# A change to a kernel

A Trainium2 kernel in Tile for eight cores. Each change is traced through the code before it is run; then its result is given, and at the end why.

## The inputs

From the reference program:

~~~python
kernel_name = 'mk_xattn_ffn_d1_seqx_r4_360664'
~~~

The reference program's inputs, by name, type and shape, before any split over the cores:

~~~text
x: bfloat16 [4, 512, 512]
ctx_1024: bfloat16 [4, 512, 256]
L0_xattn_Wq: bfloat16 [512, 512]
L0_xattn_bq: bfloat16 [512]
L0_xattn_Wk: bfloat16 [256, 512]
L0_xattn_bk: bfloat16 [512]
L0_xattn_Wv: bfloat16 [256, 512]
L0_xattn_bv: bfloat16 [512]
L0_xattn_Wkv_dca: bfloat16 [256, 1024]
L0_xattn_bkv_dca: bfloat16 [1024]
L0_xattn_qn_w: bfloat16 [32]
L0_xattn_qn_b: bfloat16 [32]
L0_xattn_kn_w: bfloat16 [32]
L0_xattn_kn_b: bfloat16 [32]
L0_xattn_kn_dca_w: bfloat16 [32]
L0_xattn_kn_dca_b: bfloat16 [32]
L0_xattn_Wo: bfloat16 [512, 512]
L0_xattn_bo: bfloat16 [512]
L0_ffn_Wr: bfloat16 [512, 7]
L0_ffn_br: bfloat16 [7]
L0_ffn_gate_bias: bfloat16 [7]
L0_ffn_Wup: bfloat16 [7, 512, 512]
L0_ffn_bup: bfloat16 [7, 512]
L0_ffn_Wgate: bfloat16 [7, 512, 512]
L0_ffn_bgate: bfloat16 [7, 512]
L0_ffn_Wdown: bfloat16 [7, 512, 512]
L0_ffn_bdown: bfloat16 [7, 512]
L0_ffn_Wsu: bfloat16 [512, 512]
L0_ffn_bsu: bfloat16 [512]
L0_ffn_Wsg: bfloat16 [512, 512]
L0_ffn_bsg: bfloat16 [512]
L0_ffn_Wsd: bfloat16 [512, 512]
L0_ffn_bsd: bfloat16 [512]
~~~

## The kernel

This version passes the check below. Parts that the changes do not touch are left out, as marked.

~~~python
import contextlib
import numpy as np
import ml_dtypes
import concourse.bass as bass
from concourse.libnrt import PhysicalAddress, TRN2_NUM_CORES_PER_NODE, get_dma_mask_from_physical, logical_to_physical_core_id
import concourse.tile as tile
from concourse import mybir
BF = mybir.dt.bfloat16
F32 = mybir.dt.float32
# ... lines 10 to 16 stand in the diff
        "ctx_1024": (("core_a", "core_b"), None, None),
    }
def _consts():
    p = np.arange(128)
    t = np.zeros((128, C_END), np.float32)
    t[:, C_ID:C_ID + 128] = np.eye(128)
    same = (p[:, None] // 32) == (p[None, :] // 32)
    t[:, C_CEN:C_CEN + 128] = np.eye(128) - same / 32.0
# ... lines 25 to 46 stand in the diff
                                         "bdown", "Wsu", "bsu", "Wsg", "bsg", "Wsd", "bsd")}
    with (
        tc.sbuf_pool(name="wts", bufs=1) as wp,
        tc.sbuf_pool(name="acts", bufs=1) as ap,
        tc.sbuf_pool(name="work", bufs=3) as kp,
        tc.psum_pool(name="ps", bufs=1) as pp,
    ):
        pre = tc.sbuf_pool(name="pre", bufs=1)
        pq = pre.__enter__()
        def big(dt=F32):
            return pp.tile([128, 2, 512], dt, name="big", tag="big", bufs=2)
        def one(shape=(128, 512), dt=F32):
            return pp.tile(list(shape), dt, name="one", tag="one", bufs=4)
        ubuf = [ap.tile([128, 4, 128], BF, name=f"ub{i}") for i in range(2)]
        sbuf = [ap.tile([128, 4, 128], BF, name=f"sb{i}") for i in range(2)]
        wz = ap.tile([128, 512], BF, name="wz")
        nc.vector.memset(wz[:], 0.0)
        wps = one()
        for _ in range(10):
            nc.tensor.matmul(wps[:], wz[:, 0:128], wz[:], start=True, stop=True)
        x_sb = ap.tile([128, 2, 512], BF, name="x_sb")
        y_sb = pq.tile([128, 4, 256], BF, name="y_sb")
        cst = wp.tile([128, C_EARLY], BF, name="cst")
        cst2 = wp.tile([128, C_END - C_EARLY], BF, name="cst2")
        wkv = wp.tile([128, 2, 1024], BF, name="wkv")
# ... lines 72 to 78 stand in the diff
        bd = wp.tile([8, 512], BF, name="bd")
        bo_row = wp.tile([1, 512], BF, name="bo_row")
        wr = wp.tile([128, 4, 16], BF, name="wr")
        rbr = wp.tile([2, 16], BF, name="rbr")
        kt = lambda a: a.rearrange("(k p) d -> p k d", p=128)
        bk_v = W["bk"].rearrange("(g hh two d) -> two g hh d", g=2, hh=4, two=2)
        bv_v = W["bv"].rearrange("(g hh two d) -> two g hh d", g=2, hh=4, two=2)
        nc.vector.memset(wr[:], 0.0)
        nc.vector.memset(rbr[:], 0.0)
        nc.vector.memset(rbr[0:1, 15:16], -3.0e38)
        big_loads = []
        def load(eng, out_ap, in_ap, behind=3):
            d = eng.dma_start(out=out_ap, in_=in_ap)
            if len(big_loads) >= behind:
                dep(tc, d, big_loads[-behind], True)
            big_loads.append(d)
        load(nc.sync, x_sb[:], x_rows(ins["x"]), 9)
        load(nc.scalar, cst[:], cst_d[:, 0:C_EARLY], 9)
        load(nc.sync, y_sb[:], kt(ins["ctx_1024"][0]), 9)
        for i in range(2):
            nc.gpsimd.dma_start(out=rows[4 + 2 * i:6 + 2 * i, :].rearrange("g (hh d) -> g hh d", hh=4),
                                in_=(bk_v, bv_v)[i][0])
# ... lines 101 to 115 stand in the diff
            nc.gpsimd.dma_start(out=rows2[2 * i:2 * i + 2, :].rearrange("g (hh d) -> g hh d", hh=4), in_=v[1])
        nc.gpsimd.dma_start(out=rows2[4:8, :], in_=W["bkv_dca"][512:1024].rearrange("(g p) -> g p", p=128))
        nc.gpsimd.dma_start(out=bo_row[:], in_=W["bo"].unsqueeze(0))
        nc.gpsimd.dma_start(out=wr[:, :, 0:7], in_=F["Wr"].rearrange("(k p) e -> p k e", p=128))
        for o, b in ((0, "br"), (8, "br")):
            nc.gpsimd.dma_start(out=rbr[0:1, o:o + 7], in_=F[b].unsqueeze(0))
        nc.gpsimd.dma_start(out=rbr[1:2, 8:15], in_=F["gate_bias"].unsqueeze(0))
        nc.gpsimd.dma_start(out=frows[0:28, :], in_=F["bup"].rearrange("e (g p) -> (e g) p", p=128))
# ... lines 124 to 127 left out
        nc.gpsimd.dma_start(out=bd[7:8, :], in_=F["bsd"].unsqueeze(0))
        wall = [wp.tile([128, 8, 4, 512], BF, name=f"wall{j}") for j in range(3)]
        wu, wg, wdn = [[w[:, (e + 7) % 8] for e in range(8)] for w in wall]
        names = [("Wsu", "Wsg", "Wsd", 7)] + [("Wup", "Wgate", "Wdown", e) for e in range(7)]
        for cols in ((0, 1), (2,)):
            for nms in names:
                e = nms[3]
                for j in cols:
                    load(nc.sync, wall[j][:, e], kt(F[nms[j]] if e == 7 else F[nms[j]][e]))
        ident = cst[:, C_ID:C_ID + 128]
        cen = cst[:, C_CEN:C_CEN + 128]
# ... lines 139 to 159 stand in the diff
            nc.vector.bn_aggr(out=out2[:, 0:2], in_=st[:])
            nc.scalar.activation(out=out2[:, 2:3], in_=out2[:, 1:2], func=AF.Ln, bias=eps_ap)
            return nc.scalar.activation(out=out2[:, 3:4], in_=out2[:, 2:3], func=AF.Exp, scale=-0.5)
        yt = pq.tile([128, 2, 512], BF, name="yt")
        xnt = pq.tile([128, 4, 256], BF, name="xnt")
        s4s = []
        for t in range(2):
            s4 = kp.tile([128, 4], F32, name="s4")
            ln_stats(x_sb[:, t, :], eps[:, 0:1], s4)
            s4s.append(s4)
        for k in range(2):
            ps = one((128, 512), BF)
            for t in range(4):
                nc.tensor.transpose(ps[:, t * 128:(t + 1) * 128], y_sb[:, t, k * 128:(k + 1) * 128], ident)
            (nc.vector.tensor_copy if k else nc.scalar.copy)(out=yt[:, k, :], in_=ps[:])
        for t in range(2):
            s4 = s4s[t]
            xn = kp.tile([128, 512], BF, name="xn")
            ap_ins = nc.vector.tensor_scalar(out=xn[:], in0=x_sb[:, t, :], scalar1=s4[:, 0:1], scalar2=s4[:, 3:4],
                                             op0=OP.subtract, op1=OP.mult)
            ps = one((128, 4, 128), BF)
            for k in range(4):
                nc.tensor.transpose(ps[:, k, :], xn[:, k * 128:(k + 1) * 128], ident)
            nc.vector.tensor_copy(out=xnt[:, :, t * 128:(t + 1) * 128], in_=ps[:])
        rt = wp.tile([128, 12], F32, name="rt")
        ps = one((128, 12), BF)
        nc.tensor.transpose(ps[:], rows[:], ident[0:12, 0:12])
        nc.vector.tensor_copy(out=rt[:], in_=ps[:])
        bk_m = [rt[:, 4 + g:5 + g] for g in range(4)]
        wkv_h = wkv[:].rearrange("p k (h two d) -> p k h two d", two=2, d=32)
# ... lines 190 to 309 stand in the diff
        mask = ap.tile([128, 2, 8], BF, name="mask")
# ... lines 311 to 363 stand in the diff
            pa = pas[t]
            s4 = kp.tile([128, 4], F32, name="s4")
            ln_stats(pa[:], eps[:, 0:1], s4)
            for half in range(2):
                hs = slice(half * 256, (half + 1) * 256)
# ... lines 369 to 374 stand in the diff
            nc.vector.tensor_copy(out=xt2[:, :, t * 128:(t + 1) * 128], in_=ps[:])
        lok = ap.tile([128, 1], BF, name="lok")
# ... lines 377 to 389 stand in the diff
            pcs = pgc[:, 16:40].rearrange("p (a e) -> p a e", a=3)
            nc.tensor.matmul(pg, ones[0:2, :], rbr[:], start=True, stop=False)
            for k in range(4):
                nc.tensor.matmul(pg, xt2[:, k, t * 128:(t + 1) * 128], wr[:, k, :], start=False, stop=(k == 3))
            gt = kp.tile([128, 16], F32, name="gt")
            m8 = kp.tile([128, 8], F32, name="m8")
            mk = kp.tile([128, 8], F32, name="mk")
            zz = kp.tile([128, 8], F32, name="zz")
            sm = kp.tile([128, 3], F32, name="sm")
            nc.vector.tensor_copy(out=gt[:], in_=pg)
            nc.vector.max(out=m8[:], in_=gt[:, 8:16])
            nc.vector.tensor_scalar(out=mask[:, t, :], in0=gt[:, 8:16], scalar1=m8[:, 1:2], scalar2=None, op0=OP.is_ge)
            if t == 0:
                nc.tensor.matmul(pcs[:, 0, :], tri, mask[:, 0, :], start=True, stop=True)
            else:
                nc.tensor.matmul(pcs[:, 1, :], ones, mask[:, 0, :], start=True, stop=False)
                nc.tensor.matmul(pcs[:, 1, :], tri, mask[:, 1, :], start=False, stop=True)
                nc.tensor.matmul(pcs[:, 2, 7:8], ones, lok[:], start=True, stop=True)
                nc.tensor.matmul(pcs[:, 2, 0:7], ones, mask[:, 0, 0:7], start=True, stop=False)
                nc.tensor.matmul(pcs[:, 2, 0:7], ones, mask[:, 1, 0:7], start=False, stop=True)
            nc.vector.tensor_tensor(out=posm[:, t, :], in0=pcs[:, t, :], in1=mask[:, t, :], op=OP.mult)
            if t == 1:
                nc.vector.tensor_scalar(out=cnt[:, 0:7], in0=pcs[:, 2, 0:7], scalar1=1.0, scalar2=128.0, op0=OP.max,
                                        op1=OP.min)
                okc = kp.tile([128, 1], F32, name="okc")
                nc.vector.reduce_max(out=okc[:], in_=pcs[:, 2, 0:7], axis=AX.X)
                last_cnt[0] = nc.vector.scalar_tensor_tensor(out=cnt[:, 7:8], in0=okc[:], scalar=128.0, in1=pcs[:, 2, 7:8],
                                               op0=OP.is_le, op1=OP.mult)
            nc.vector.tensor_scalar(out=mk[:], in0=gt[:, 8:16], scalar1=m8[:, 1:2], scalar2=1.0, op0=OP.is_ge,
                                    op1=OP.subtract)
            nc.vector.scalar_tensor_tensor(out=zz[:], in0=mk[:], scalar=1e30, in1=gt[:, 0:8], op0=OP.mult, op1=OP.add)
            nc.vector.reduce_max(out=sm[:, 2:3], in_=zz[:], axis=AX.X, negate=True)
            ex = nc.scalar.activation(out=zz[:], in_=zz[:], func=AF.Exp, bias=sm[:, 2:3], accum_out=sm[:, 0:1])
            nc.vector.reciprocal(out=sm[:, 1:2], in_=sm[:, 0:1])
            nc.vector.tensor_scalar(out=prob[:, t, 0:7], in0=zz[:, 0:7], scalar1=sm[:, 1:2], scalar2=None, op0=OP.mult)
            nc.gpsimd.tensor_copy(out=pb[:, t, 0:7], in_=prob[:, t, 0:7])
            return ex
        def router_t(t):
            ps = one((8, 128), BF)
            nc.tensor.transpose(ps[:], pb[:, t, :], ident)
# ... lines 430 to 433 left out
        def up0(t):
            pu = one((128, 4, 128))
# ... lines 436 to 439 left out
            with tc.issue_after(last_cnt[0].ins) if t else contextlib.nullcontext():
                nc.vector.tensor_tensor(out=us[:, t], in0=pu[:],
                                        in1=frt[:, 28:32].unsqueeze(2).to_broadcast([128, 4, 128]), op=OP.add)
        def gate0(t, past=False):
            sl = kp.tile([128, 4, 128], BF, name="sl0")
            ph = one((128, 4, 128))
            for i in range(4):
                for k in range(4):
                    nc.tensor.matmul(ph[:, i, :], wg[0][:, k, i * 128:(i + 1) * 128], us[:, t, k, :],
                                     start=(k == 0), stop=(k == 3))
            with tc.issue_after(last_exp.ins) if not past else contextlib.nullcontext():
                for i in range(4):
                    nc.scalar.activation(out=sl[:, i, :], in_=ph[:, i, :], func=AF.Silu, bias=frt[:, 60 + i:61 + i])
            return nc.gpsimd.tensor_mul(out=gs[:, :, t * 128:(t + 1) * 128], in0=sl[:], in1=us[:, t])
        frt = wp.tile([128, 64], F32, name="frt")
        def biases():
# ... lines 456 to 502 stand in the diff
                            mybir.EngineType.Pool, mybir.EngineType.SP], min_val=0,
            max_val=128, skip_runtime_bounds_check_because="clamped to 1..128, or to 0..128, when it is written")
        *ns, fast = ns
        regs_of = {}
        for eng, name in ((nc.tensor, "pe"), (nc.vector, "dve"), (nc.scalar, "act")):
            regs = [eng.shape_register(i) for i in range(7)]
            shapes = [[(1, n)] for n in ns]
            if name == "act":
# ... lines 511 to 513 left out
                eng.move_shape(regs[i:i + 4], shapes[i:i + 4])
            regs_of[name] = regs
        def sized(name, e, f, aps, kw):
            r = regs_of[name][e - 1]
            return f(**{k: a.shape_from_register(r) for k, a in aps.items()}, **kw)
        def exact_attention(xp):
            parts = ((0, 496), (496, 512))
            tm = xp.tile([128, 2, 512], BF, name="xtm")
# ... lines 522 to 529 stand in the diff
                    in1=cst[:, bass.ds(hh + C_B, 1)].unsqueeze(2).to_broadcast([128, 1, 128]), op=OP.mult)
                s = one()
                nc.tensor.matmul(s[:], qm[:], kT[:, bass.ds(g, 1), :], start=True, stop=True)
                mx = xp.tile([128, 2], F32, name="xmx")
                nl = xp.tile([128, 2], F32, name="xnl")
                p = xp.tile([128, 512], BF, name="xp")
                sc = 32 * float(32 ** -0.5)
                for j, (lo, hi) in enumerate(parts):
                    nc.vector.reduce_max(out=mx[:, j:j + 1], in_=s[:, lo:hi], axis=AX.X)
                nc.vector.tensor_scalar(out=mx[:], in0=mx[:], scalar1=-sc, scalar2=None, op0=OP.mult)
                for j, (lo, hi) in enumerate(parts):
                    nc.scalar.activation(out=p[:, lo:hi], in_=s[:, lo:hi], func=AF.Exp, scale=sc,
                                         bias=mx[:, j:j + 1], accum_out=nl[:, j:j + 1])
                nc.vector.reciprocal(out=nl[:], in_=nl[:])
                for j, (lo, hi) in enumerate(parts):
                    nc.vector.tensor_scalar(out=p[:, lo:hi], in0=p[:, lo:hi], scalar1=nl[:, j:j + 1], scalar2=None,
                                            op0=OP.mult)
                ps = one((128, 4, 128), BF)
                for kt in range(4):
                    nc.tensor.transpose(ps[:, kt, :], p[:, kt * 128:(kt + 1) * 128], ident)
                pT = xp.tile([128, 4, 128], BF, name="xpT")
                nc.vector.tensor_copy(out=pT[:], in_=ps[:])
                po = one((128, 32))
                for j, v in enumerate(vh):
                    nc.tensor.matmul(po[:], pT[:, min(j, 3), :], v, start=(j == 0), stop=(j == 4))
                nc.vector.tensor_copy(out=tm[:].rearrange("p t d -> p (t d)")[:, bass.ds(i * 32, 32)], in_=po[:])
            for t in range(2):
                pc = one((128, 4, 128))
                for g in range(4):
                    nc.tensor.matmul(pc[:, g, :], tm[:, t, g * 128:(g + 1) * 128], ident, start=True, stop=True)
                nc.vector.tensor_tensor(out=ctxt[:, t], in0=pc[:],
                                        in1=bvt[:].unsqueeze(2).to_broadcast([128, 4, 128]), op=OP.add)
                residual(t)
                for g in range(4):
                    project(t, g)
        def exact_ffn(xp):
            for t in range(2):
                acc = one()
                nc.tensor.matmul(acc[:], probT[:, t * 128:(t + 1) * 128], bd[:], start=True, stop=True)
                nc.vector.tensor_tensor(out=x1[:, t, :], in0=acc[:], in1=x1[:, t, :], op=OP.add)
            with tc.For_i(0, 8) as e:
# ... lines 571 to 573 left out
                for w, src, dst, col in ((wall[0], xt2, u, 0), (wall[1], u, h, 32)):
                    ph = big()
                    pv = ph[:].rearrange("p a (b n) -> p (a b) n", b=2)
                    for i in range(4):
                        for k in range(4):
                            nc.tensor.matmul(pv[:, i, :], w[:, bass.ds(e, 1), k, i * 128:(i + 1) * 128], src[:, k, :],
                                             start=(k == 0), stop=(k == 3))
                    nc.vector.tensor_tensor(out=dst[:], in0=pv, in1=frt[:, bass.ds(col + 4 * e, 4)].unsqueeze(
                        2).to_broadcast([128, 4, 256]), op=OP.add)
                nc.scalar.activation(out=s[:], in_=h[:], func=AF.Silu)
                nc.vector.tensor_mul(out=s[:], in0=s[:], in1=u[:])
                for t in range(2):
                    acc = one()
                    for k in range(4):
                        nc.tensor.matmul(acc[:], s[:, k, t * 128:(t + 1) * 128], wall[2][:, bass.ds(e, 1), k, :],
                                         start=(k == 0), stop=(k == 3))
                    nc.vector.scalar_tensor_tensor(out=x1[:, t, :], in0=acc[:], scalar=prob[:, t, bass.ds(e, 1)],
                                                   in1=x1[:, t, :], op0=OP.mult, op1=OP.add)
            for a in (posm, prob, pb, probT, us, gs):
                nc.vector.memset(a[:], 0.0)
        up0(1)
        pre.__exit__(None, None, None)
        with tc.If(fast < 128, name="exact"):
            with tc.sbuf_pool(name="exact", bufs=1) as xp:
# ... lines 598 to 603 stand in the diff
                exact_ffn(xp)
        junk = wp.tile([1, 1], F32, name="junk")
        to_silu = nc.scalar.activation(out=junk[:], in_=posm[0:1, 0, 0:1], func=AF.Silu)
        ffn = tc.sbuf_pool(name="ffn", bufs=2, reuse_waits="tile")
        fp = ffn.__enter__()
        selTs, gTs, sels = {}, {}, {}
        xbuf = [fp.tile([128, 4, 128], BF, name=f"xb{i}", bufs=1) for i in range(2)]
        pss = fp.tile([128, 8], F32, name="pss", bufs=1)
        def gather(e):
            sel = fp.tile([128, 2, 128], BF, name=f"sel{e}", bufs=1)
            for t in range(2):
                nc.vector.tensor_scalar(out=sel[:, t, :], in0=iota, scalar1=posm[:, t, e - 1:e], scalar2=None,
                                        op0=OP.is_equal)
            px = one((128, 4, 128))
# ... lines 618 to 626 left out
        def back(e):
            sel = sels[e]
            px = big()
            for t in range(2):
                nc.tensor.matmul(px[:, 0, t * 128:(t + 1) * 128], sel[:, t, :], ident, start=True, stop=True)
            for t in range(2):
                nc.tensor.matmul(px[:, 0, 256:257], sel[:, t, :], pb[:, t, e - 1:e], start=(t == 0), stop=(t == 1))
            selT = fp.tile([128, 2, 128], BF, name=f"selT{e}", bufs=1)
            nc.scalar.copy(out=selT[:].rearrange("p t n -> p (t n)"), in_=px[:, 0, 0:256])
            nc.vector.tensor_copy(out=pss[:, e:e + 1], in_=px[:, 0, 256:257])
            selTs[e] = selT
        def up(e):
            col = 4 * (e - 1)
            pu = one((128, 4, 128))
# ... lines 641 to 644 left out
            for i in range(4):
                sized("dve", e, nc.vector.tensor_scalar, dict(out=ubuf[e % 2][:, i, :], in0=pu[:, i, :]),
                      dict(scalar1=frt[:, col + i:col + i + 1], scalar2=None, op0=OP.add))
        def gate(e):
            col = 32 + 4 * (e - 1)
            ph = one((128, 4, 128))
# ... lines 651 to 654 left out
            if True:
                for i in range(4):
                    sized("act", e, nc.scalar.activation, dict(out=sbuf[e % 2][:, i, :], in_=ph[:, i, :]),
                          dict(func=AF.Silu, bias=frt[:, col + i:col + i + 1]))
            gT = fp.tile([128, 4, 128], BF, name=f"gT{e}", bufs=1)
# ... lines 660 to 675 left out
        mine = [ap.tile(s, BF, name=f"mine{i}") for i, s in enumerate(shapes)]
        every = [fp.tile([128, 7, s[1] * 256], BF, name=f"every{i}", bufs=1) for i, s in enumerate(shapes)]
# ... lines 678 to 680 left out
        def base(acc, t, c, first):
            cs = slice(c * 256, (c + 1) * 256)
            ts = slice(t * 128, (t + 1) * 128)
            nc.tensor.matmul(acc, probT[:, ts], bd[:, cs], start=first, stop=False, skip_group_check=True)
            for k in range(4):
                nc.tensor.matmul(acc, gs[:, k, ts], wdn[0][:, k, cs], start=False, stop=False, skip_group_check=True)
        def down(e0, c):
            es = [e for e in (e0, e0 + 1) if e < 8]
            pe = big()
            for i, e in enumerate(es):
# ... lines 691 to 693 left out
            eo = fp.tile([128, 512], BF, name="eo", bufs=4)
            for i, e in enumerate(es):
                dst, src = eo[:, i * 256:(i + 1) * 256], pe[:, 0, i * 256:(i + 1) * 256]
                if i == 0:
                    nc.scalar.mul(out=dst, in_=src, mul=pss[:, e:e + 1])
                else:
                    nc.vector.tensor_scalar(out=dst, in0=src, scalar1=pss[:, e:e + 1], scalar2=None, op0=OP.mult)
            return [(e, eo[:, i * 256:(i + 1) * 256]) for i, e in enumerate(es)]
        def scatter(acc, t, eos):
            for e, eo in eos:
                nc.tensor.matmul(acc, selTs[e][:, t, :], eo, start=False, stop=(e == 7), skip_group_check=True)
        acc = one((128, 2, 256))
# ... lines 706 to 714 left out
        accs = [one((128, 256)) for _ in range(2)]
# ... lines 716 to 718 left out
        nc.vector.tensor_tensor(out=mine[0][:], in0=acc[:], in1=x1[:, :, 0:256], op=OP.add)
# ... lines 720 to 723 left out
        for t in range(2):
            scatter(accs[t][:], t, eos)
            nc.vector.tensor_tensor(out=mine[1 + t][:, 0, :], in0=accs[t][:], in1=x1[:, t, 256:512], op=OP.add)
# ... lines 727 to 739 left out
        for i, (ts, cs) in enumerate(((slice(0, 2), slice(0, 256)), (slice(0, 1), slice(256, 512)),
                                      (slice(1, 2), slice(256, 512)))):
# ... lines 742 to 755 left out
def _ap(h):
    return h[tuple(slice(None) for _ in h.shape)]
~~~

## The check

Each version is built for the chip and then run in the instruction-level simulator with its race detector on. The run must end, and the outputs must be finite and agree with the reference within bounds. A version can fail by a data race, a semaphore race, a deadlock, NaN or inf, wrong values, a read of memory that it has not written, or a refusal by the build. The simulator fills memory that was never written with NaN and refuses most reads of bytes that still belong to an earlier tile. Tile gives a tile its slot at its first write; tiles of one tag take their slots in the order in which the code first writes them, while other ready work may be reordered; a deadlock over slots is found when the kernel is built.

## Change 1, to the kernel above

~~~diff
--- before.py
+++ after.py
@@ -10,7 +10,7 @@
 AF = mybir.ActivationFunctionType
 OP = mybir.AluOpType
 AX = mybir.AxisListType
-C_ID, C_CEN, C_B, C_MASK, C_EARLY, C_TRI, C_ONE, C_IOTA, C_END = 0, 128, 256, 272, 274, 274, 402, 530, 658
+C_ID, C_CEN, C_B, C_EARLY, C_MASK, C_TRI, C_ONE, C_IOTA, C_END = 0, 128, 256, 260, 260, 324, 452, 580, 708
 def input_shard_spec():
     return {
         "x": (("core_a", "core_b"), "hbm", None),
@@ -25,22 +25,15 @@
     t[:, C_TRI:C_TRI + 128] = p[:, None] <= p[None, :]
     t[:, C_ONE:C_ONE + 128] = 1.0
     t[:, C_IOTA:C_IOTA + 128] = p[None, :] + 1
-    for g in range(2):
-        for h in range(8):
-            t[:, C_B + g * 8 + h] = ((p // 32 + 4 * g) == h) / 32.0
-    t[:, C_MASK] = p < 112
-    t[:, C_MASK + 1] = p >= 112
-    e = np.zeros((8, 256), np.float32)
-    for g in range(2):
-        for m in range(128):
-            e[4 * g + m // 32, g * 128 + m] = 1.0
-    return t.astype(ml_dtypes.bfloat16), e.astype(ml_dtypes.bfloat16)
+    for h in range(4):
+        t[:, C_B + h] = (p // 32 == h) / 32.0
+    t[:, C_MASK:C_MASK + 32] = (p < 112)[:, None]
+    t[:, C_MASK + 32:C_MASK + 64] = (p >= 112)[:, None]
+    return t.astype(ml_dtypes.bfloat16)
 def kernel(tc, ins, outs):
     nc = tc.nc
     out = outs[0]
-    cst_np, exp_np = _consts()
-    cst_d = nc.inline_tensor(cst_np, name="cst_tab")
-    exp_d = nc.inline_tensor(exp_np, name="exp_tab")
+    cst_d = nc.inline_tensor(_consts(), name="cst_tab")
     W = {k: _ap(ins["L0_xattn_" + k]) for k in ("Wq", "bq", "Wk", "bk", "Wv", "bv", "Wkv_dca", "bkv_dca",
                                           "qn_w", "qn_b", "kn_w", "kn_dca_w", "Wo", "bo")}
     F = {k: _ap(ins["L0_ffn_" + k]) for k in ("Wr", "br", "gate_bias", "Wup", "bup", "Wgate", "bgate", "Wdown",
@@ -72,7 +65,6 @@
         wd = wp.tile([128, 2, 1024], BF, name="wd")
         wq = wp.tile([128, 4, 512], BF, name="wq")
         wo = wp.tile([128, 4, 512], BF, name="wo")
-        etab = pq.tile([8, 256], BF, name="etab")
         rows = wp.tile([12, 128], BF, name="rows")
         rows2 = wp.tile([12, 128], BF, name="rows2")
         frows = wp.tile([64, 128], BF, name="frows")
@@ -101,15 +93,15 @@
         nc.gpsimd.dma_start(out=rows[8:12, :], in_=W["bkv_dca"][0:512].rearrange("(g p) -> g p", p=128))
         nc.gpsimd.dma_start(out=rows[0:4, :], in_=W["bq"].rearrange("(g p) -> g p", p=128))
         load(nc.scalar, wkv[:, :, 0:512], kt(W["Wk"]), 9)
-        load(nc.sync, wq[:], kt(W["Wq"]), 9)
+        load(nc.sync, wq[:, :, 0:256], kt(W["Wq"][:, 0:256]), 9)
         load(nc.scalar, wd[:, :, 0:512], kt(W["Wkv_dca"][:, 0:512]), 9)
         nc.scalar.preload_act_table_set("natural_log_exp_and_others")
-        load(nc.sync, wkv[:, :, 512:1024], kt(W["Wv"]), 4)
-        nc.gpsimd.dma_start(out=etab[:], in_=exp_d[:, :])
         for i, b in ((8, "qn_b"), (9, "kn_w"), (10, "kn_dca_w"), (11, "qn_w")):
             nc.gpsimd.dma_start(out=rows2[i:i + 1, :].rearrange("a (r d) -> a r d", r=4),
                                 in_=W[b].unsqueeze(0).unsqueeze(0).to_broadcast([1, 4, 32]))
-        load(nc.sync, wd[:, :, 512:1024], kt(W["Wkv_dca"][:, 512:1024]), 4)
+        load(nc.sync, wkv[:, :, 512:1024], kt(W["Wv"]), 9)
+        load(nc.sync, wd[:, :, 512:1024], kt(W["Wkv_dca"][:, 512:1024]), 5)
+        load(nc.sync, wq[:, :, 256:512], kt(W["Wq"][:, 256:512]), 4)
         load(nc.sync, cst2[:], cst_d[:, C_EARLY:C_END], 4)
         load(nc.sync, wo[:], kt(W["Wo"]), 4)
         for i, v in enumerate((bk_v, bv_v)):
@@ -139,21 +131,16 @@
         tri = cst2[:, C_TRI - C_EARLY:C_TRI - C_EARLY + 128]
         ones = cst2[:, C_ONE - C_EARLY:C_ONE - C_EARLY + 128]
         iota = cst2[:, C_IOTA - C_EARLY:C_IOTA - C_EARLY + 128]
-        cmask = cst[:, C_MASK:C_MASK + 2]
+        cmask = cst2[:, C_MASK - C_EARLY:C_MASK - C_EARLY + 64].rearrange("p (m c) -> p m c", m=2)
         eps = wp.tile([128, 2], F32, name="eps")
         nc.vector.memset(eps[:, 0:1], 1e-5)
         nc.vector.memset(eps[:, 1:2], 1e-6)
-        ym3 = pq.tile([128, 2, 128], BF, name="ym3")
-        yd3 = pq.tile([128, 2, 128], BF, name="yd3")
-        nc.vector.memset(ym3[:], 0.0)
-        nc.vector.memset(yd3[:], 0.0)
         prob = ap.tile([128, 2, 8], F32, name="prob")
         pb = ap.tile([128, 2, 8], BF, name="pb")
         nc.vector.memset(prob[:], 1.0)
         nc.vector.memset(pb[:], 1.0)
-        v012 = ap.tile([128, 3, 16, 33], BF, name="v012")
-        v3 = ap.tile([128, 16, 66], BF, name="v3")
-        nc.vector.memset(v012[:, :, :, 32:33], 1.0)
+        v012 = ap.tile([128, 3, 16, 32], BF, name="v012")
+        v3 = ap.tile([128, 2, 16, 32], BF, name="v3")
         def ln_stats(src, eps_ap, out2):
             st = kp.tile([128, 6], F32, name="st")
             nc.vector.bn_stats(out=st[:], in_=src)
@@ -190,120 +177,115 @@
         wk = pq.tile([128, 2, 512], BF, name="wk")
         with tc.issue_after(ap_ins.ins):
             for half in range(2):
-                nc.vector.tensor_copy(
+                (nc.gpsimd if half else nc.vector).tensor_copy(
                     out=wk[:, :, half * 256:(half + 1) * 256].rearrange("p k (h d) -> p k h d", d=32),
                     in_=wkv_h[:, :, half * 8:(half + 1) * 8, 0, :])
-        rawk = pq.tile([128, 4, 512], BF, name="rawk")
-        rawq = pq.tile([128, 4, 256], BF, name="rawq")
-        ck = pq.tile([128, 4, 512], BF, name="ck")
-        cq = pq.tile([128, 4, 256], BF, name="cq")
-        sqk = pq.tile([128, 4, 512], BF, name="sqk")
-        sqq = pq.tile([128, 4, 256], BF, name="sqq")
+        raw = pq.tile([128, 4, 768], BF, name="raw")
+        ckq = pq.tile([128, 4, 768], BF, name="ckq")
+        sq = pq.tile([128, 4, 768], BF, name="sq")
         kT = ap.tile([128, 4, 512], BF, name="kT")
         qT = ap.tile([128, 4, 256], BF, name="qT")
-        nc.vector.tensor_copy(out=ym3[:, :, 0:112], in_=yt[:, :, 384:496])
-        nc.vector.tensor_copy(out=yd3[:, :, 112:128], in_=yt[:, :, 496:512])
-        nc.vector.tensor_copy(out=v3[:, :, 32:33], in_=cmask[:, 0:1].unsqueeze(1).to_broadcast([128, 16, 1]))
-        nc.vector.tensor_copy(out=v3[:, :, 65:66], in_=cmask[:, 1:2].unsqueeze(1).to_broadcast([128, 16, 1]))
         def raw_k(g, act):
-            sl = slice(g * 128, (g + 1) * 128)
             ps = one()
             for k in range(2):
-                nc.tensor.matmul(ps[:, 0:496], wk[:, k, sl], yt[:, k, 0:496], start=(k == 0), stop=(k == 1))
+                nc.tensor.matmul(ps[:, 0:496], wk[:, k, g * 128:(g + 1) * 128], yt[:, k, 0:496], start=(k == 0),
+                                 stop=(k == 1))
             if act:
-                nc.scalar.activation(out=rawk[:, g, 0:496], in_=ps[:, 0:496], func=AF.Identity, bias=bk_m[g])
+                nc.scalar.activation(out=raw[:, g, 0:496], in_=ps[:, 0:496], func=AF.Identity, bias=bk_m[g])
             else:
-                nc.vector.tensor_scalar(out=rawk[:, g, 0:496], in0=ps[:, 0:496], scalar1=bk_m[g], scalar2=None,
+                nc.vector.tensor_scalar(out=raw[:, g, 0:496], in0=ps[:, 0:496], scalar1=bk_m[g], scalar2=None,
                                         op0=OP.add)
-        def raw_q(half):
-            ps = one((128, 2, 256))
-            for i in range(2):
-                g = 2 * half + i
-                for k in range(4):
-                    nc.tensor.matmul(ps[:, i, :], wq[:, k, g * 128:(g + 1) * 128], xnt[:, k, :], start=(k == 0),
-                                     stop=(k == 3))
-            nc.vector.tensor_tensor(out=rawq[:, 2 * half:2 * half + 2, :], in0=ps[:],
-                                    in1=rt[:, 2 * half:2 * half + 2].unsqueeze(2).to_broadcast([128, 2, 256]),
-                                    op=OP.add)
+        def raw_q(g):
+            ps = one((128, 256))
+            for k in range(4):
+                nc.tensor.matmul(ps[:], wq[:, k, g * 128:(g + 1) * 128], xnt[:, k, :], start=(k == 0), stop=(k == 3))
+            nc.vector.tensor_scalar(out=raw[:, g, 512:768], in0=ps[:], scalar1=rt[:, g:g + 1], scalar2=None,
+                                    op0=OP.add)
         def raw_dca():
             ps = one((128, 4, 16))
             for g in range(4):
                 for k in range(2):
                     nc.tensor.matmul(ps[:, g, :], wd[:, k, g * 128:(g + 1) * 128], yt[:, k, 496:512],
                                      start=(k == 0), stop=(k == 1))
-            nc.vector.tensor_tensor(out=rawk[:, :, 496:512], in0=ps[:],
+            nc.vector.tensor_tensor(out=raw[:, :, 496:512], in0=ps[:],
                                     in1=rt[:, 8:12].unsqueeze(2).to_broadcast([128, 4, 16]), op=OP.add)
-        def center_k(half):
-            hs = slice(2 * half, 2 * half + 2)
-            psc = big()
-            for i in range(2):
-                nc.tensor.matmul(psc[:, i, :], cen, rawk[:, 2 * half + i, :], start=True, stop=True)
-            nc.scalar.copy(out=ck[:, hs, :], in_=psc[:])
-            (nc.gpsimd if half else nc.vector).tensor_mul(out=sqk[:, hs, :], in0=ck[:, hs, :], in1=ck[:, hs, :])
-        def center_q(half):
-            hs = slice(2 * half, 2 * half + 2)
-            psc = one((128, 2, 256))
-            nc.tensor.matmul(psc[:], cen, rawq[:, hs, :], start=True, stop=True)
-            nc.scalar.copy(out=cq[:, hs, :], in_=psc[:])
-            (nc.gpsimd if half else nc.vector).tensor_mul(out=sqq[:, hs, :], in0=cq[:, hs, :], in1=cq[:, hs, :])
-        lnv = pq.tile([8, 768], F32, name="lnv")
-        rstd = [pq.tile([8, 768], BF, name=f"rstd{i}") for i in range(2)]
-        def inv_std(half):
-            for lo, hi, sq in ((0, 512, sqk), (512, 768, sqq)):
-                st = one((128, hi - lo))
-                for i in range(2):
-                    nc.tensor.matmul(st[0:8, :], cst[:, C_B + 8 * i:C_B + 8 * i + 8], sq[:, 2 * half + i, :],
-                                     start=(i == 0), stop=(i == 1))
-                nc.scalar.activation(out=lnv[:, lo:hi], in_=st[0:8, :], func=AF.Ln, bias=eps[0:8, 1:2])
-                nc.scalar.activation(out=rstd[half][:, lo:hi], in_=lnv[:, lo:hi], func=AF.Exp, scale=-0.5)
+        def two_parts(early):
+            if early:
+                b = big()
+                return b, b[:, 0, :], b[:, 1, 0:256]
+            return None, one()[:], one((128, 256))[:]
+        def center(g, early):
+            b, pk, pv = two_parts(early)
+            nc.tensor.matmul(pk, cen, raw[:, g, 0:512], start=True, stop=True)
+            nc.tensor.matmul(pv, cen, raw[:, g, 512:768], start=True, stop=True)
+            if early:
+                nc.scalar.copy(out=ckq[:, g, :], in_=b[:].rearrange("p a n -> p (a n)")[:, 0:768])
+            else:
+                nc.scalar.copy(out=ckq[:, g, 0:512], in_=pk)
+                nc.vector.tensor_copy(out=ckq[:, g, 512:768], in_=pv)
+            (nc.vector if early else nc.gpsimd).tensor_mul(out=sq[:, g, :], in0=ckq[:, g, :], in1=ckq[:, g, :])
+        rstd = [pq.tile([128, 6, 128], BF, name=f"rstd{g}") for g in range(4)]
+        def inv_std(g, early):
+            st = one((128, 6, 4))
+            for i in range(6):
+                nc.tensor.matmul(st[:, i, :], sq[:, g, i * 128:(i + 1) * 128], cst[:, C_B:C_B + 4], start=True,
+                                 stop=True)
+            lnv = kp.tile([128, 6, 4], F32, name="lnv")
+            nc.scalar.activation(out=lnv[:], in_=st[:], func=AF.Ln, bias=eps[:, 1:2])
+            r = kp.tile([128, 6, 4], BF, name="r")
+            nc.scalar.activation(out=r[:], in_=lnv[:], func=AF.Exp, scale=-0.5)
+            (nc.vector if early else nc.gpsimd).tensor_copy(
+                out=rstd[g][:].rearrange("p i (h d) -> p (i h) d", h=4),
+                in_=r[:].rearrange("p i h -> p (i h)").unsqueeze(2).to_broadcast([128, 24, 32]))
         rt2 = wp.tile([128, 12], F32, name="rt2")
         bvt = wp.tile([128, 4], F32, name="bvt")
+        cmf = wp.tile([128, 2], F32, name="cmf")
         def vectors2():
             ps = one((128, 12), BF)
             nc.tensor.transpose(ps[:], rows2[:], ident[0:12, 0:12])
             nc.vector.tensor_copy(out=rt2[:], in_=ps[:])
             nc.gpsimd.tensor_add(out=bvt[:], in0=rt2[:, 0:4], in1=rt2[:, 4:8])
             nc.gpsimd.tensor_copy(out=wr[:, :, 8:15], in_=wr[:, :, 0:7])
-        def expand(g):
-            et = etab[:, (g % 2) * 128:(g % 2) * 128 + 128]
-            r = rstd[g // 2]
-            ps = one()
-            nc.tensor.matmul(ps[:], et, r[:, 0:512], start=True, stop=True)
+            nc.gpsimd.tensor_copy(out=cmf[:], in_=cmask[:, :, 0])
+        def expand(g, early):
+            _, pk, pv = two_parts(early)
+            for i in range(6):
+                dst = pk[:, i * 128:(i + 1) * 128] if i < 4 else pv[:, (i - 4) * 128:(i - 3) * 128]
+                nc.tensor.matmul(dst, rstd[g][:, i, :], ident, start=True,
+                                 stop=True)
+            nc.vector.scalar_tensor_tensor(out=qT[:, g, :], in0=pv, scalar=rt2[:, 11:12], in1=ckq[:, g, 512:768],
+                                           op0=OP.mult, op1=OP.mult)
             for lo, hi, w in ((0, 496, 9), (496, 512, 10)):
-                nc.vector.scalar_tensor_tensor(out=kT[:, g, lo:hi], in0=ps[:, lo:hi], scalar=rt2[:, w:w + 1],
-                                               in1=ck[:, g, lo:hi], op0=OP.mult, op1=OP.mult)
-            ps = one((128, 256))
-            nc.tensor.matmul(ps[:], et, r[:, 512:768], start=True, stop=True)
-            nc.vector.scalar_tensor_tensor(out=qT[:, g, :], in0=ps[:], scalar=rt2[:, 11:12], in1=cq[:, g, :],
-                                           op0=OP.mult, op1=OP.mult)
+                nc.vector.scalar_tensor_tensor(out=kT[:, g, lo:hi], in0=pk[:, lo:hi], scalar=rt2[:, w:w + 1],
+                                               in1=ckq[:, g, lo:hi], op0=OP.mult, op1=OP.mult)
             nc.vector.tensor_scalar(out=qT[:, g, :], in0=qT[:, g, :], scalar1=rt2[:, 8:9], scalar2=None, op0=OP.add)
-        def value(t):
-            ps = one()
+        def value(t, half, act):
+            ps = one((128, 8, 32))
+            hs = slice(8 * half, 8 * half + 8)
             for k in range(2):
-                if t < 4:
-                    lhs = yt[:, k, t * 128:(t + 1) * 128] if t < 3 else ym3[:, k, :]
-                    nc.tensor.matmul(ps[:], lhs, wkv_h[:, k, :, 1, :], start=(k == 0), stop=(k == 1))
-                else:
-                    nc.tensor.matmul(ps[:], yd3[:, k, :], wd[:, k, 512:1024], start=(k == 0), stop=(k == 1))
-            dst = v012[:, t, :, 0:32] if t < 3 else (v3[:, :, 0:32] if t == 3 else v3[:, :, 33:65])
-            src = ps[:].rearrange("p (h d) -> p h d", d=32)
-            (nc.vector.tensor_copy if t < 3 else nc.scalar.copy)(out=dst, in_=src)
+                rhs = wkv_h[:, k, hs, 1, :] if t < 4 else wd[:, k, 512 + 256 * half:768 + 256 * half]
+                nc.tensor.matmul(ps[:], yt[:, k, min(t, 3) * 128:min(t, 3) * 128 + 128], rhs, start=(k == 0),
+                                 stop=(k == 1))
+            if t < 3:
+                (nc.scalar.copy if act else nc.vector.tensor_copy)(out=v012[:, t, hs, :], in_=ps[:])
+            elif act:
+                nc.scalar.mul(out=v3[:, t - 3, hs, :], in_=ps[:], mul=cmf[:, t - 3:t - 2])
+            else:
+                nc.vector.tensor_scalar(out=v3[:, t - 3, hs, :], in0=ps[:], scalar1=cmf[:, t - 3:t - 2], scalar2=None,
+                                        op0=OP.mult)
         raw_k(0, True)
-        raw_k(1, True)
         raw_q(0)
         raw_dca()
-        center_k(0)
+        center(0, True)
+        raw_k(1, True)
         raw_q(1)
-        center_q(0)
-        raw_k(2, False)
         vectors2()
-        inv_std(0)
-        raw_k(3, False)
-        center_q(1)
-        center_k(1)
-        expand(0)
-        for t in range(5):
-            value(t)
+        inv_std(0, True)
+        center(1, True)
+        for t in range(3):
+            value(t, 0, True)
+        expand(0, True)
+        inv_std(1, True)
         x1 = ap.tile([128, 2, 512], F32, name="x1")
         xn2 = ap.tile([128, 2, 512], BF, name="xn2")
         xt2 = ap.tile([128, 4, 256], BF, name="xt2")
@@ -311,53 +293,54 @@
         probT = ap.tile([8, 256], BF, name="probT")
         posm = ap.tile([128, 2, 8], F32, name="posm")
         cnt = ap.tile([128, 8], mybir.dt.int32, name="cnt")
-        lall = ap.tile([128, 2, 4, 8], F32, name="lall")
+        rlim = ap.tile([128, 256], F32, name="rlim")
+        nc.gpsimd.memset(rlim[:], 0.0)
         ctxt = ap.tile([128, 2, 4, 128], BF, name="ctxt")
         pos, tms, pas = {}, {}, {}
-        def scores(t, g, pr):
+        def scores(t, g, half):
             s = big()
-            pt = kp.tile([128, 2, 512], BF, name="pt")
-            for kt in range(4):
-                for j in range(2):
-                    b = 32 * (2 * pr + j)
-                    nc.tensor.matmul(s[:, j, kt * 128:(kt + 1) * 128],
-                                     kT[b:b + 32, g, kt * 128:(kt + 1) * 128],
-                                     qT[b:b + 32, g, t * 128:(t + 1) * 128], start=True, stop=True)
-            nc.scalar.activation(out=pt[:], in_=s[:], func=AF.Exp, scale=float(32 ** -0.5))
+            sv = s[:].rearrange("p a (b k q) -> p (a b) k q", b=2, k=2)
+            pt = kp.tile([128, 4, 2, 128], BF, name="pt")
+            for k in range(2):
+                for hh in (0, 2, 1, 3):
+                    kt = 2 * half + k
+                    nc.tensor.matmul(sv[:, hh, k, :], kT[32 * hh:32 * hh + 32, g, kt * 128:(kt + 1) * 128],
+                                     qT[32 * hh:32 * hh + 32, g, t * 128:(t + 1) * 128], start=True, stop=True)
+            nc.scalar.activation(out=pt[:].rearrange("p h k q -> p (h k q)"), in_=s[:].rearrange("p a n -> p (a n)"),
+                                 func=AF.Exp, scale=float(32 ** -0.5))
             return pt
-        def weigh(t, g, pr, pt):
-            if pr == 0:
-                pos[t, g] = one()
+        def weigh(t, g, half, pt):
+            if half == 0:
+                pos[t, g] = one((128, 4, 128))
             po = pos[t, g]
-            for j in range(2):
-                hh = 2 * pr + j
-                h = 4 * g + hh
-                nc.tensor.matmul(po[:, 66 * hh:66 * hh + 66], pt[:, j, 384:512], v3[:, h, :], start=True, stop=False)
-                for kt in range(3):
-                    nc.tensor.matmul(po[:, 66 * hh:66 * hh + 33], pt[:, j, kt * 128:(kt + 1) * 128],
-                                     v012[:, kt, h, :], start=False, stop=(kt == 2))
-            if pr == 0:
+            for k in range(2):
+                kt = 2 * half + k
+                jobs = [(0, lambda h: v012[:, kt, h, :] if kt < 3 else v3[:, 0, h, :]),
+                        (1, lambda h: ones[:, 0:32] if kt < 3 else cmask[:, 0, :])]
+                if kt == 3:
+                    jobs += [(2, lambda h: v3[:, 1, h, :]), (3, lambda h: cmask[:, 1, :])]
+                for c, lhs in jobs:
+                    for hh in range(4):
+                        nc.tensor.matmul(po[32 * hh:32 * hh + 32, c, :], lhs(4 * g + hh), pt[:, hh, k, :],
+                                         start=(kt == 0 and c == 0), stop=(kt == 3), skip_group_check=True)
+            if half == 0:
                 return
-            pov = po[:, 0:264].rearrange("p (h m d) -> p h m d", h=4, m=2)
-            rl = kp.tile([128, 4, 2], F32, name="rl")
-            nc.vector.reciprocal(out=rl[:].unsqueeze(3), in_=pov[:, :, :, 32:33])
-            tm = kp.tile([128, 2, 4, 32], BF, name="tm")
-            nc.vector.tensor_tensor(out=tm[:].rearrange("p m h d -> p h m d"), in0=pov[:, :, :, 0:32],
-                                    in1=rl[:].unsqueeze(3).to_broadcast([128, 4, 2, 32]), op=OP.mult)
-            nc.vector.tensor_copy(out=lall[:, t, g, :].rearrange("p (h m) -> p h m", m=2).unsqueeze(3),
-                                  in_=pov[:, :, :, 32:33])
-            tms[t, g] = tm
+            pov = po[:].rearrange("p (m c) q -> p m c q", m=2)
+            rr = kp.tile([128, 2, 128], F32, name="rr", bufs=2)
+            nc.vector.reciprocal(out=rr[:], in_=pov[:, :, 1, :])
+            tm = kp.tile([128, 2, 128], F32, name="tm", bufs=2)
+            nc.vector.tensor_tensor(out=tm[:], in0=pov[:, :, 0, :], in1=rr[:], op=OP.mult)
+            nc.vector.scalar_tensor_tensor(out=ctxt[:, t, g, :], in0=tm[:, 0, :], scalar=bvt[:, g:g + 1],
+                                           in1=tm[:, 1, :], op0=OP.add, op1=OP.add)
+            rf = rr[:].rearrange("p m q -> p (m q)")
+            rc = kp.tile([128, 256], F32, name="rc", bufs=2)
+            nc.gpsimd.tensor_scalar(out=rc[:], in0=rf, scalar1=1e-15, scalar2=1e15, op0=OP.max, op1=OP.min)
+            nc.gpsimd.tensor_tensor(out=rc[:], in0=rf, in1=rc[:], op=OP.subtract)
+            nc.gpsimd.tensor_add(out=rlim[:], in0=rlim[:], in1=rc[:])
         def residual(t):
             pas[t] = one()
             nc.tensor.matmul(pas[t][:], ident, x_sb[:, t, :], start=True, stop=False)
             nc.tensor.matmul(pas[t][:], ones[0:1, :], bo_row[:], start=False, stop=False)
-        def context(t, g):
-            po = pos[t, g]
-            for m in range(2):
-                nc.tensor.matmul(po[:, 264:392], tms[t, g][:, m].rearrange("p h d -> p (h d)"), ident,
-                                 start=(m == 0), stop=(m == 1))
-            nc.vector.tensor_scalar(out=ctxt[:, t, g, :], in0=po[:, 264:392], scalar1=bvt[:, g:g + 1], scalar2=None,
-                                    op0=OP.add)
         def project(t, g):
             nc.tensor.matmul(pas[t][:], ctxt[:, t, g, :], wo[:, g, :], start=False, stop=(g == 3))
         def norm2(t):
@@ -369,6 +352,7 @@
                 nc.vector.tensor_scalar(out=xn2[:, t, hs], in0=pa[:, hs], scalar1=s4[:, 0:1],
                                         scalar2=s4[:, 3:4], op0=OP.subtract, op1=OP.mult)
             nc.scalar.copy(out=x1[:, t, :], in_=pa[:])
+        def norm2_t(t):
             ps = one((128, 4, 128), BF)
             for k in range(4):
                 nc.tensor.transpose(ps[:, k, :], xn2[:, t, k * 128:(k + 1) * 128], ident)
@@ -377,13 +361,9 @@
         for b in ubuf + sbuf:
             nc.gpsimd.memset(b[:], 0.0)
         def in_range():
-            lr = lall[:].rearrange("p t g h -> p (t g h)")
-            ge = kp.tile([128, 64], F32, name="ge")
-            le = kp.tile([128, 64], F32, name="le")
-            nc.gpsimd.tensor_scalar(out=ge[:], in0=lr, scalar1=1e-15, scalar2=None, op0=OP.is_ge)
-            nc.gpsimd.tensor_scalar(out=le[:], in0=lr, scalar1=1e15, scalar2=None, op0=OP.is_le)
-            nc.gpsimd.tensor_mul(out=ge[:], in0=ge[:], in1=le[:])
-            nc.vector.tensor_reduce(out=lok[:], in_=ge[:], axis=AX.X, op=OP.min)
+            lim = kp.tile([128, 1], F32, name="lim")
+            nc.vector.reduce_sum(out=lim[:], in_=rlim[:], axis=AX.X)
+            nc.vector.tensor_scalar(out=lok[:], in0=lim[:], scalar1=0.0, scalar2=None, op0=OP.is_equal)
         def router(t):
             pgc = one((128, 40))
             pg = pgc[:, 0:16]
@@ -456,47 +436,51 @@
             ps = one((128, 64), BF)
             nc.tensor.transpose(ps[:], frows[:], ident[0:64, 0:64])
             nc.vector.tensor_copy(out=frt[:], in_=ps[:])
-        def warm(po):
-            for _ in range(4):
-                nc.tensor.matmul(po[:, 392:512], wz[:, 0:128], wz[:, 0:120], start=False, stop=False,
-                                 skip_group_check=True)
-        groups = [(0, 0), (0, 1), (1, 0), (0, 2), (0, 3), (1, 1), (1, 2), (1, 3)]
-        pairs = [(t, g, pr) for t, g in groups for pr in range(2)]
-        todo = {i: [] for i in range(-1, 16)}
+        groups = [(0, 0), (1, 0), (0, 1), (0, 2), (0, 3), (1, 1), (1, 2), (1, 3)]
+        chunks = [(t, g, half) for t, g in groups for half in range(2)]
+        todo = {i: [] for i in range(16)}
         def at(i, f, *a):
             todo[i].append(lambda: f(*a))
-        at(-1, expand, 1)
-        at(1, inv_std, 1)
-        at(2, residual, 0)
-        at(3, expand, 2)
-        at(5, expand, 3)
+        at(0, value, 3, 0, True)
+        at(0, value, 4, 0, True)
+        at(0, expand, 1, True)
+        at(0, raw_k, 2, False)
+        at(0, raw_q, 2)
+        at(1, center, 2, False)
+        at(1, raw_k, 3, False)
+        at(1, raw_q, 3)
+        at(2, inv_std, 2, False)
+        at(2, center, 3, False)
+        at(3, expand, 2, False)
+        at(3, inv_std, 3, False)
+        for t in range(5):
+            at(4 if t < 3 else 5, value, t, 1, t % 2 == 0)
+        at(5, expand, 3, False)
         at(6, biases)
-        for m, (t, g) in enumerate(groups[:-1]):
-            at(2 * m + 3, context, t, g)
-            if t == 0:
-                at(2 * m + 3, project, t, g)
+        at(8, residual, 0)
+        for g in range(3):
+            at(9, project, 0, g)
+        at(11, project, 0, 3)
         at(11, norm2, 0)
         at(12, residual, 1)
         at(12, project, 1, 0)
+        at(13, norm2_t, 0)
         at(13, project, 1, 1)
-        at(13, router, 0)
+        at(14, router, 0)
         at(14, up0, 0)
         at(15, project, 1, 2)
         at(15, router_t, 0)
-        pts = {0: scores(*pairs[0])}
-        for i, p in enumerate(pairs):
-            for f in todo[i - 1]:
+        pts = {i: scores(*chunks[i]) for i in range(2)}
+        for i, p in enumerate(chunks):
+            if i + 2 < 16:
+                pts[i + 2] = scores(*chunks[i + 2])
+            weigh(*p, pts.pop(i))
+            for f in todo[i]:
                 f()
-            if i + 1 < len(pairs):
-                pts[i + 1] = scores(*pairs[i + 1])
-            weigh(*p, pts.pop(i))
-            warm(pos[p[0], p[1]])
-        for f in todo[15]:
-            f()
-        context(1, 3)
         project(1, 3)
+        norm2(1)
+        norm2_t(1)
         in_range()
-        norm2(1)
         last_exp = router(1)
         _, ns = nc.values_load_multi_w_load_instructions(
             cnt[0:1, 0:8], [mybir.EngineType.PE, mybir.EngineType.Activation, mybir.EngineType.DVE,
@@ -522,8 +506,8 @@
             with tc.For_i(0, 32) as i:
                 t, h = i // 16, i % 16
                 g, hh = h // 4, h % 4
-                vh = [v012[:, kt, bass.ds(h, 1), 0:32] for kt in range(3)]
-                vh += [v3[:, bass.ds(h, 1), lo:lo + 32] for lo in (0, 33)]
+                vh = [v012[:, kt, bass.ds(h, 1), :] for kt in range(3)]
+                vh += [v3[:, m, bass.ds(h, 1), :] for m in range(2)]
                 qm = xp.tile([128, 128], BF, name="xqm")
                 nc.vector.tensor_tensor(
                     out=qm[:].unsqueeze(1), in0=qT[:, bass.ds(g, 1), bass.ds(t * 128, 128)],
@@ -598,6 +582,7 @@
                 exact_attention(xp)
                 for t in range(2):
                     norm2(t)
+                    norm2_t(t)
                 for t in range(2):
                     last_exp = router(t)
                     router_t(t)
~~~

### Trace

1. Hunks in diff order.
 - Constants: `C_B` shrinks to 4 columns, `C_MASK` becomes 64 columns in `cst2`, and `exp_tab` goes.
 - `etab` goes. Loads: `Wq` is split in halves and Wv/Wd are reordered.
 - `cmask` becomes a [128,2,32] view of `cst2`. `ym3`/`yd3` go. `v012` loses its ones column and `v3` becomes [128,2,16,32].
 - The prologue: `raw`, `ckq`, `sq` merged, `center`, `inv_std` and `expand` per g, `two_parts` over tags "big"/"one", `rstd` per g, `cmf`, `value` in halves.
 - Attention: `rlim`; `scores` packs four heads into one "big"; `weigh` writes `po` by column tiles; `context` goes.
 - `norm2_t` is split off, `in_range` is rewritten, the schedule is rewritten, and the exact path follows the new layout.

2. Constants. `C_EARLY` = 260 = 256 + 4. `cst2` then holds mask 64, tri 128, ones 128 and iota 128, which is 448 = 708 − 260. The exact path reads `cst[:, bass.ds(hh + C_B, 1)]` with hh = 0..3, inside the four columns. Closed.

3. Loads. Could a `behind` index form a cycle? `wkv` second half is load 7 with 9, so it gets no edge. `wd` second half has `behind=5` with seven earlier loads, so it depends on index 2, `y_sb`. Every edge points backwards. Both halves of `wq` are written: g = 0, 1 read columns 0..255 and g = 2, 3 read 256..511. Closed.

4. Prologue values. `raw_k(0)` writes 0:496, `raw_dca` writes 496:512 for all g, and `raw_q(0)` writes 512:768, all before `center(0, True)`. For g = 2 and 3, `raw_k` and `raw_q` are issued at todo 0 and 1, ahead of `center` at 1 and 2. `inv_std` gives `st[token, i, h]`, the mean square of a 32-channel block, and `r` is broadcast over 24×32 into `rstd[g]`. `matmul(dst, rstd[g][:, i, :], ident)` returns channel by token. `kT` takes 4 blocks and `qT` takes 2. Each matmul uses `start=True` and nothing accumulates across them. Closed.

5. Values. For t = 3 and 4, `yt[:, k, 384:512]` is the left operand, and `cmf` zeroes rows from 112 up or below 112. `cmf` is written by `vectors2`, before any `value` call with t ≥ 3. Heads 0..7 are ready before chunk 1 reads t = 2..4. Heads 8..15 are issued at todo 4 and 5, before chunk 6, the first with g = 2. Closed.

6. `weigh`. Would `start=False` on c = 1, 2, 3 add onto stale PSUM? `start=(kt == 0 and c == 0)` is issued once per hh, at output partitions 32hh..32hh+31. The Trainium skill's PSUM page says such a write clears the bits of the whole bank in the quadrants it touches. So c = 1 at kt = 0 overwrites and later ones add, while c = 2, 3 first arrive at kt = 3 and overwrite. Quadrants are separate, so the start of hh = 1 leaves hh = 0 alone. All four c blocks are written before `reciprocal`. Closed. These are column tiles in disjoint partitions, which may share a bank.

7. `ctxt` = num0/den0 + `bvt` + num1/den1 in channel-by-token form, which `project` uses as its left operand. The `tensor_tensor` and the final `scalar_tensor_tensor` have at most one PSUM tensor. The Pool instructions read `rr` and `rc` in SBUF only. `rlim` is zeroed first, and it stays zero when the reciprocals lie in 1e-15..1e15, so `lok` is 1. Closed.

8. Slots. "one" has 4. The most held together: `pos` of the last group, `pas[1]`, and `pgc` or `pu`, each of which is evacuated without needing a later tile. Non-early `center` needs two beside `pos`, so three. `pt` has 3 slots for chunks i, i+1, i+2, and `scores(i+2)` follows `weigh(i-1)`. The `big` tiles of `scores`, `center` and `expand` are emptied by one Exp or by the copies and products after `center`/`expand`. No slot cycle is seen.

9. Space, in bytes per partition with 32-byte padding, for printed tiles; `us` and `gs` are inferred from their indexing at 2048 each. wts 119616, acts 36608, work 19872: 176096. `pre` is y_sb, yt, xnt, wk at 2048 each plus raw, ckq, sq, rstd at 6144 each: 32768, total 208864 against about 212800. The ffn pool's printed tiles come to 34848, total 210944. It fits as printed. Tiles on left-out lines cannot be counted, so a refusal stays possible but unshown.

10. `scores`. `sv = s[:].rearrange("p a (b k q) -> p (a b) k q", b=2, k=2)` gives hh = 2a + b, so hh = 0, 1 lie in bank 0 of the tile and hh = 2, 3 in bank 1. The operands are `kT[32 * hh:32 * hh + 32, ...]` and `qT[32 * hh:...]`, with K = 32 and row tile hh. The output covers all 128 partitions.
 - k = 0: row 0 → bank 0 columns 0..127; row 2 → bank 1 columns 0..127; row 1 → bank 0 columns 256..383; row 3 → bank 1 columns 256..383.
 - k = 1: the same rows and banks, columns 128..255 and 384..511.

 Before, `s[:, j, ...]` with b = 32(2pr + j) gave each of the two row tiles its own bank, and the other pair a different tile.

11. Does queue order separate row 0 and row 1 in bank 0? The order `(0, 2, 1, 3)` puts one matmul between them. The Trainium skill's TensorE page gives about 4 ns between starts of matmuls in different row groups, while one with N = 128 streams for 53 ns warm. So row 1 starts while row 0 still writes bank 0, and one matmul in between does not part them. The PSUM page says different row tiles may not access one bank at the same time, that software must order them, and that measured runs raise a collision at four or more fp32 columns; here there are 128. Completion in program order does not stop the overlap. Tile gives two TensorE instructions queue order only, and no semaphore lies between them. This does not close: it occurs in the first `scores(0, 0, 0)` and in every chunk after.

12. Other mixed row counts, such as `ones[0:1, :]` after `ident` in `residual`, involve a full-height tile that shares row group 0, so they are not disjoint row tiles. `norm2_t` is called in both paths after `norm2`, and `project(0, 3)` at 11 precedes `norm2(0)`. Closed.

13. Weighing. Values, bits, slots and printed space hold up. The fault met first is in `scores`: two row tiles write one PSUM bank with nothing ordering them, on every schedule. The forecast is a PSUM bank conflict. The remaining doubt is whether the detector treats two instructions of one TensorE queue as ordered; if it does, the version should pass.

Verdict before the run: it fails with a data race (chance of passing: 40 in 100).

### Result

The version failed with a data race.

~~~text
concourse.bass_interp.WorkerRaceCondition: Worker process crashed during simulation: 1 (exit code 1), 2 (exit code 1), 3 (exit code 1), 4 (exit code 1), 5 (exit code 1), 6 (exit code 1), 7 (exit code 1), 8 (exit code 1)
Worker 1 raised bass_rust.PsumBankConflict: PSUM bank conflict (core 0): PE WRITE(big_386) and the earlier PE WRITE(big_386) both use PSUM bank 6, partitions 0-31, and nothing orders them: the earlier instruction is PE instruction #154 and engine PE is only synchronized with PE instructions through #152. PSUM collision: two Tensor Engine matmuls from different row tiles (stationary operands at SBUF partitions 0 and 32, tiling mode 32x128) write the same PSUM bank quadrant (partitions 0-127 and 0-127) without ordering. The PE array runs different row tiles of one tiling mode concurrently; on tr [cut]
Prior Instruction I-388 :  PE Matmult wait:S[DVE_88]>=31 out=[dt.float32@big_386_set:[[1024, 128], [1, 128]]] in=[dt.bfloat16@qT_267_set:[[1024, 32], [1, 128]], dt.bfloat16@kT_266_set:[[2048, 32], [1, 128]]] start_tensor_calc=True stop_tensor_calc=True tile_size=(32, 128) tile_position=(0, 0) ldweights=False  layer=timed_kernel
Current Instruction I-390 :  PE Matmult out=[dt.float32@big_386_set+256:[[1024, 128], [1, 128]]] in=[dt.bfloat16@qT_267_set+32768:[[1024, 32], [1, 128]], dt.bfloat16@kT_266_set+65536:[[2048, 32], [1, 128]]] start_tensor_calc=True stop_tensor_calc=True tile_size=(32, 128) tile_position=(32, 0) ldweights=False  layer=timed_kernel
Prior Instruction Traceback:
File "kernel.py", line 473, in kernel
pts = {i: scores(*chunks[i]) for i in range(2)}
File "kernel.py", line 307, in scores
nc.tensor.matmul(sv[:, hh, k, :], kT[32 * hh:32 * hh + 32, g, kt * 128:(kt + 1) * 128],
~~~

## Trying a fix

Steps 10 and 11 found it. I-388 is hh = 0, tile_position (0, 0), and I-390 is hh = 1 at (32, 0), 256 columns on; both write bank 6 of big_386 in `scores`, and PE is synchronized only through #152. The repair must give each row tile of a chunk its own bank. The message is cut.

~~~diff
--- before.py
+++ after.py
@@ -298,22 +298,21 @@
         ctxt = ap.tile([128, 2, 4, 128], BF, name="ctxt")
         pos, tms, pas = {}, {}, {}
-        def scores(t, g, half):
+        def scores(t, g, pr):
             s = big()
-            sv = s[:].rearrange("p a (b k q) -> p (a b) k q", b=2, k=2)
-            pt = kp.tile([128, 4, 2, 128], BF, name="pt")
-            for k in range(2):
-                for hh in (0, 2, 1, 3):
-                    kt = 2 * half + k
-                    nc.tensor.matmul(sv[:, hh, k, :], kT[32 * hh:32 * hh + 32, g, kt * 128:(kt + 1) * 128],
+            pt = kp.tile([128, 2, 4, 128], BF, name="pt")
+            for kt in range(4):
+                for j in range(2):
+                    hh = 2 * pr + j
+                    nc.tensor.matmul(s[:, j, kt * 128:(kt + 1) * 128],
+                                     kT[32 * hh:32 * hh + 32, g, kt * 128:(kt + 1) * 128],
                                      qT[32 * hh:32 * hh + 32, g, t * 128:(t + 1) * 128], start=True, stop=True)
             nc.scalar.activation(out=pt[:].rearrange("p h k q -> p (h k q)"), in_=s[:].rearrange("p a n -> p (a n)"),
                                  func=AF.Exp, scale=float(32 ** -0.5))
             return pt
-        def weigh(t, g, half, pt):
-            if half == 0:
+        def weigh(t, g, pr, pt):
+            if pr == 0:
                 pos[t, g] = one((128, 4, 128))
             po = pos[t, g]
-            for k in range(2):
-                kt = 2 * half + k
+            for kt in range(4):
                 jobs = [(0, lambda h: v012[:, kt, h, :] if kt < 3 else v3[:, 0, h, :]),
                         (1, lambda h: ones[:, 0:32] if kt < 3 else cmask[:, 0, :])]
@@ -321,8 +320,9 @@
                     jobs += [(2, lambda h: v3[:, 1, h, :]), (3, lambda h: cmask[:, 1, :])]
                 for c, lhs in jobs:
-                    for hh in range(4):
-                        nc.tensor.matmul(po[32 * hh:32 * hh + 32, c, :], lhs(4 * g + hh), pt[:, hh, k, :],
+                    for j in range(2):
+                        hh = 2 * pr + j
+                        nc.tensor.matmul(po[32 * hh:32 * hh + 32, c, :], lhs(4 * g + hh), pt[:, j, kt, :],
                                          start=(kt == 0 and c == 0), stop=(kt == 3), skip_group_check=True)
-            if half == 0:
+            if pr == 0:
                 return
             pov = po[:].rearrange("p (m c) q -> p m c q", m=2)
@@ -438,10 +438,8 @@
             nc.vector.tensor_copy(out=frt[:], in_=ps[:])
         groups = [(0, 0), (1, 0), (0, 1), (0, 2), (0, 3), (1, 1), (1, 2), (1, 3)]
-        chunks = [(t, g, half) for t, g in groups for half in range(2)]
+        chunks = [(t, g, pr) for t, g in groups for pr in range(2)]
         todo = {i: [] for i in range(16)}
         def at(i, f, *a):
             todo[i].append(lambda: f(*a))
-        at(0, value, 3, 0, True)
-        at(0, value, 4, 0, True)
         at(0, expand, 1, True)
         at(0, raw_k, 2, False)
@@ -472,4 +470,6 @@
         at(15, router_t, 0)
         pts = {i: scores(*chunks[i]) for i in range(2)}
+        value(3, 0, True)
+        value(4, 0, True)
         for i, p in enumerate(chunks):
             if i + 2 < 16:
~~~

A chunk now covers two heads and all four key blocks, so each row tile has its own bank, and a slot is reused only after its Exp. The first `weigh` now reads `v3`, hence the two `value` calls moved ahead of it; heads 8 to 15 are still ready before chunk 6. Tile sizes and slot counts stay. Each head still clears only its own quadrant of `po`. A second fault hidden behind the first, in `weigh` or later, is the main doubt. Chance of passing: 80 in 100.

The patched version passed the check.

The run confirms that with one row tile per bank of each `big` tile the check passes, and that the check finds no second fault behind the first; the patched version was not run on a chip. Separate banks are not the only possible repair, as the try has it: a real wait between the row tiles that share a bank would order them too. It cures the fault and adds no wait between the row tiles. It gives up the packing of four heads into one chunk, and the first `weigh` now needs `v3`, so the two `value` calls come before it.

## Why change 1 failed

The deciding rule stands in the message and in the Trainium skill's PSUM page: different row tiles may not write one bank quadrant at the same time, and software must order them. Before the change, `s[:, j, kt * 128:(kt + 1) * 128]` with `b = 32 * (2 * pr + j)` protected these lines, since each bank of a tile took one row tile.

The fault is real on a chip too: that page records error 1004 measured from four fp32 columns up; here there are 128.

The trace in hindsight. The forecast before the run of change 1 was right. Steps 10 and 11 decided it: the bank assignment, then the finding that queue order does not separate the row tiles.

Step 9 rested partly on left-out lines: `us` and `gs` were inferred, and unprinted tiles were not counted. The first result settles step 13's doubt: the detector does not take PE queue order as ordering two row tiles. The build also reached simulation, so step 9's possible refusal did not occur. The patched version passed with the accumulation of step 6 kept, now two heads at a time.

To carry over. When matmuls with short contractions are repacked into PSUM tiles, list for each one its row tile (start partition of the operands), its tiling mode and its bank; two different row tiles of one tiling mode in one bank quadrant need real ordering, and one matmul issued between them is none.
